# A change to a kernel

A Trainium2 kernel in raw Bass. Each change is traced through the code before it is run; then its result is given, and at the end why.

## The inputs

From the reference program:

~~~python
kernel_name = 'mk_adaln_ffn_d2_seqx_r4_22bd80'
~~~

The reference program's inputs, by name, type and shape:

~~~text
x: float32 [32, 64, 1024]
itok_B_0_15: int32 [32]
itok_B_3_7: int32 [32]
L0_cond_weights: float32 [16, 64, 64]
L0_ffn_lora_A: float32 [8, 16, 1024]
L0_ffn_lora_B: float32 [8, 1024, 16]
L0_ffn_W: float32 [1024, 1024]
L0_ffn_bias: float32 [1024]
L0_ffn_lora_weights: float32 [8]
L1_cond_A: float32 [8, 1024, 16]
L1_cond_B: float32 [8, 16, 1024]
L1_ffn_gate_codes: int32 [2752, 1024]
L1_ffn_gate_scales: float32 [2752, 16]
L1_ffn_up_codes: int32 [2752, 1024]
L1_ffn_up_scales: float32 [2752, 16]
L1_ffn_down_codes: int32 [1024, 2752]
L1_ffn_down_scales: float32 [1024, 43]
~~~

## The kernel

This version passes the check below. Parts that the changes do not touch are left out, as marked.

~~~python
from contextlib import ExitStack
import math
import numpy as np
import concourse.bass as bass
from concourse import mybir
F32 = mybir.dt.float32
F32R = mybir.dt.float32r
I32 = mybir.dt.int32
ALU = mybir.AluOpType
ACT = mybir.ActivationFunctionType
ds = bass.ds
NF4 = [-1.0, -0.6961928009986877, -0.5250730514526367, -0.39491748809814453, -0.28444138169288635,
       -0.18477343022833234, -0.09105003625154495, 0.0, 0.07958029955625534, 0.16093020141124725,
       0.24611230194568634, 0.33791524171829224, 0.44070982933044434, 0.5626170039176941,
       0.7229568362236023, 1.0]
U89 = (0.08134990185499191, -0.5712189078330994, -1.0950580886515127e-08)
U1011 = (0.0918029323220253, -0.6719170212745667, None)
L67 = (0.09120000153779984, -0.6382500529289246, 7.450580596923828e-09)
L45 = (0.09966795146465302, -0.6831132173538208, 2.9802322387695312e-08)
L23 = (0.1301555633544922, -0.7853841781616211, None)
L01 = (0.30380719900131226, -1.0, None)
U1213 = (0.12190717458724976, -1.0221762657165527, None)
U1415 = (0.2770431339740753, -3.155647039413452, None)
BASE = U1011
MERGES = [(U89, "max"), (L67, "min"), (L45, "min"), (L23, "min"), (L01, "min"), (U1213, "max"), (U1415, "max")]
COMBOS = len(MERGES)
NLINES = COMBOS + 1
def check_lines():
    def line(code, of):
        return np.float32(np.float64(code) * of[0] + of[1])
    for code, level in enumerate(NF4):
        t = max(np.float32(0.0), line(code, BASE))
        for of, op in MERGES:
            merged = line(code, of) if of[2] is None else np.float32(line(code, of) + np.float32(of[2]))
            t = max(t, merged) if op == "max" else min(t, merged)
        assert np.float32(level) == t
def adaln_ffn(nc, x, cond_id, adapter_id, cond_w, lora_a, lora_b, w0, bias0, lora_w, ad_a, ad_b,
              gate_codes, gate_scales, up_codes, up_scales, down_codes, down_scales, out):
    check_lines()
    SAMPLES, CH, D = x.shape
    P = 128
    ROWS = SAMPLES * CH
    NT = ROWS // P
    PER = P // CH
    DC = D // P
    HALF = 512
    NCOND = cond_w.shape[0]
    NAD, RANK, _ = ad_b.shape
    LORA_SCALE = 32 / lora_a.shape[1]
    HID = gate_codes.shape[0]
    BLK = D // gate_scales.shape[1]
    SB = gate_scales.shape[1]
    DSB = down_scales.shape[1]
    FULL = HID // P
    REM = HID - FULL * P
    TAIL = FULL
    NB = ROWS // HALF
    TPB = HALF // P
    ST = 12
    WD = 8
    WD_EARLY = 2
    IN = 4
    OS = 3
    CR = 4
    XS = 3
    RING = COMBOS - 2
    assert 2 * REM == P and BLK == 64 and RANK == 16 and NAD * RANK == P and FULL == 21 and NT == 16
    UNITS = [(kind, c) for c in range(12) for kind in "gu"]
    UNITS[-2:-2] = [("d", 0)]
    UNITS += [("d", 1)]
    PHASE_A_UNITS = len(UNITS)
    UNITS += [("d", 2)]
    BY_GROUP = [
# ... lines 74 to 80 left out
    GROUPS = [range(0, 3), range(3, 7), range(7, 11), range(11, 15), range(15, 19), range(19, 22)]
    FIRST = [2, 0, 0, 0, 0, 0]
    SPANS = [14, 16, 16, 15, 15, 0]
    NG = len(GROUPS)
    LAST = NT * (NG - 1)
    PLACE_A = {}
# ... lines 87 to 91 left out
    TURN_AT = {-1: PHASE_A_UNITS}
# ... lines 93 to 96 left out
    NU = len(UNITS)
    assert sorted(UNITS) == sorted([("t", TAIL)] + [(k, c) for c in range(FULL) for k in "gu"]
                                   + [("d", c) for c in range(FULL + 1)])
    GU_NO = [sum(k != "d" for k, _ in UNITS[:n]) for n in range(NU + 1)]
    D_NO = [sum(k == "d" for k, _ in UNITS[:n]) for n in range(NU + 1)]
    CODE_COUNT = [16 * sum(1 + (UNITS[m][1] == TAIL) for m in range(n % 2, n + 1, 2)) for n in range(NU)]
    UNIT_OF = {unit: n for n, unit in enumerate(UNITS)}
    GROUP_OF = {c: g for g, chunks in enumerate(GROUPS) for c in chunks}
    STEPS = COMBOS + 1
    STEPS_SETUP = 8
    STEPS_A = [13] * NT
    LEAD = 2
    LINES_AT = [STEPS_SETUP + LEAD + sum(STEPS_A[:t]) for t in range(NT + 1)]
    AHEAD = 0.8
    def steps_by(slot):
        at, done = -1.0, LINES_AT[NT] - LEAD
        for place, n in sorted(TURN_AT.items()):
            if place < 0:
                continue
            then, due = max(place - AHEAD, 0.0), STEPS * (n + 1)
            if slot <= then:
                return done + math.ceil((due - done) * (slot - at) / (then - at))
            at, done = then, due
        return done
    x_rows = x.rearrange("s c d -> (s c) d")
    out_rows = out.rearrange("s c d -> (s c) d")
    with ExitStack() as ctx:
        def sb(name, shape, dt, where=ctx):
            return where.enter_context(nc.sbuf_tensor(name, shape, dt))
        def sem(name):
            return ctx.enter_context(nc.semaphore(name))
        ident = sb("ident", [P, P], F32)
        one = sb("one", [P, 1], F32)
        d_scales = sb("d_scales", [P, DC, DSB], F32)
        gu_scales = sb("gu_scales", [P, FULL + 1, 2, SB], F32)
        mask = sb("mask", [P, SAMPLES], F32)
        ad_at = sb("ad_at", [P, DC, NAD, RANK], F32)
        ga_f = sb("ga_f", [P, 2, P], F32)
# ... lines 135 to 137 left out
        codes = sb("codes", [P, 2, D], I32)
        ring = sb("ring", [P, RING, D], F32)
        val = sb("val", [P, 3, D], F32)
        wt = sb("wt", [P, DC, P], F32)
        setup = ExitStack()
        la = sb("la", [P, D], F32, setup)
        ad_braw = sb("ad_braw", [P, D], F32, setup)
        w_late = [sb(f"w_stage{jc}", [P, DC, P], F32, setup) for jc in range(1, DC)]
        w_stage = [sb("w_stage0", [P, DC, P], F32, setup)] + w_late
        lbq = sb("lbq", [P, DC, P], F32, setup)
        setup.close()
        st_hi = sb("st_hi", [P, ST, 2, P], F32R)
        st_lo = sb("st_lo", [P, ST, 2, P], F32R)
        wd_early_hi = sb("wd_early_hi", [P, WD_EARLY, D], F32R)
# ... lines 152 to 167 left out
        part_ad = sb("part_ad", [P, 1], I32, phase_a)
        part_f = sb("part_f", [P, 1], F32, phase_a)
        phase_a.close()
        lb = wt.rearrange("p (n q) r -> p n (q r)", n=NAD)
        lbt_hi, la_hi = bx_hi[:, 0:D], bx_hi[:, D:2 * D]
        lbt_lo, la_lo = bx_lo[:, 0:D], bx_lo[:, D:2 * D]
        ad_araw = x1t[:, :, :]
# ... lines 175 to 180 left out
        ps_y = ctx.enter_context(nc.psum_tensor("ps_y", [P, D], F32))
        ps_z = ctx.enter_context(nc.psum_tensor("ps_z", [P, D], F32))
        ps_t = ctx.enter_context(nc.psum_tensor("ps_t", [P, D], F32))
        ps_gu = ctx.enter_context(nc.psum_tensor("ps_gu", [P, D], F32))
# ... lines 185 to 194 left out
        gu_scales_in = sem("gu_scales_in")
# ... lines 196 to 221 left out
        combo = sem("combo")
        scaled = sem("scaled")
        turned = sem("turned")
        evicted = sem("evicted")
        wd_lo_ready = sem("wd_lo_ready")
        tail_low = sem("tail_low")
        ga_mm = sem("ga_mm")
        ga_evac = sem("ga_evac")
# ... lines 230 to 241 left out
        bx_masked = sem("bx_masked")
# ... lines 243 to 252 left out
        def wait(eng, semaphore, count):
            if count > 0:
                eng.wait_ge(semaphore, count)
        def val_of(n):
            return val[:, n % 3, :]
        def wd_of(c, parts):
            early, late = parts
            slot = c % WD
            return early[:, slot, :] if slot < WD_EARLY else late[:, slot - WD_EARLY, :]
        WD_HI, WD_LO = (wd_early_hi, wd_late_hi), (wd_early_lo, wd_late_lo)
        def is_gu(n):
            return n is not None and UNITS[n][0] != "d"
        def left_over(t):
            return PLACE_A.get((t, 1), PLACE_A.get((t, 0)))
        def chunk_no(g, b, k):
            return NB * GROUPS[g].start + len(GROUPS[g]) * b + k
        def next_block(g, b):
            return (g, b + 1) if b < NB - 1 else (g + 1, 0)
        def gate_ups_at(g, b, s):
            g2, b2 = next_block(g, b)
            if g2 == NG:
                return []
            count = len(GROUPS[g2])
            return [(g2, b2, k) for k in range(count) if k * TPB // count == s]
        def last_reader(c):
            return GU_NO[UNIT_OF["t" if c == TAIL else "u", c]] + 1
        def ga_bank(n):
            return ps_gu[:, (GU_NO[n] % 2) * P:(GU_NO[n] % 2 + 1) * P] if n < PHASE_A_UNITS else ps_t[:, 0:P]
        def bx_bank(t):
            return ps_u[:, 0:P] if t < NT - 1 else ps_t[:, 0:P]
        block = ctx.enter_context(nc.Block())
        @block.sync
        def _(sp):
            def load_codes(n):
                kind, c = UNITS[n]
                slot, signal = n % 2, codes_in[n % 2]
                wait(sp, lines, NLINES * (n - 1))
                if kind == "d" and c == TAIL:
                    for half in range(2):
                        sp.dma_start(codes[:, slot, :].rearrange("p (t i) -> p t i", t=DC)[:, :, half * REM:(half + 1) * REM],
                                     down_codes.rearrange("(t p) i -> p t i", p=P)[:, :, c * P:HID]).then_inc(signal, 16)
                elif kind == "d":
                    sp.dma_start(codes[:, slot, :].rearrange("p (t i) -> p t i", t=DC),
                                 down_codes.rearrange("(t p) i -> p t i", p=P)[:, :, c * P:(c + 1) * P]
                                 ).then_inc(signal, 16)
                elif kind == "t":
                    for half, src in enumerate((gate_codes, up_codes)):
                        sp.dma_start(codes[half * REM:(half + 1) * REM, slot, :], src[c * P:HID, :]).then_inc(signal, 16)
                else:
                    src = gate_codes if kind == "g" else up_codes
                    sp.dma_start(codes[:, slot, :], src[c * P:(c + 1) * P, :]).then_inc(signal, 16)
            def load_x(t):
                slot = t % XS
                if t >= XS:
                    sp.wait_ge(x1t_mm, t - XS + 1)
                    sp.wait_ge(x1_out[slot], 16 * (t // XS))
                sp.dma_start(xs[:, slot, :], x_rows[t * P:(t + 1) * P, :]).then_inc(x_in[slot], 16)
            def start_out(b):
                sp.dma_start(out_rows[b * HALF:(b + 1) * HALF, :], bias0.partition_broadcast(HALF)
                             ).then_inc(bias_out[b], 16)
            def load_w(jc):
                sp.dma_start(w_stage[jc][:, :, :], w0.rearrange("(q p) j -> p q j", p=P)[:, :, jc * P:(jc + 1) * P]
                             ).then_inc(w_in[jc], 16)
# ... lines 316 to 330 left out
            start_out(0)
            n = 2
            for t in range(NT):
                while NLINES * (n - 1) <= LINES_AT[t] + STEPS_A[t] // 2:
                    load_codes(n)
                    n += 1
                if t + 2 < NT:
# ... lines 338 to 342 left out
            def read_back(t):
                place, before = t % RING, LAST + t - NT
                if t == 0:
                    sp.wait_ge(combo, COMBOS * NU)
                if t >= RING:
                    sp.wait_ge(sum_out[place], 16 * (t // RING))
                sp.wait_ge(acc_out[before % OS], 16 * (before // OS + 1))
                sp.dma_start(ring[:, place, :], out_rows[t * P:(t + 1) * P, :]).then_inc(back_in[place], 16)
            def store_sum(t):
                if t == NT - 1:
                    for h in range(2):
                        sp.wait_ge(out_sum, t + h + 1)
                        sp.dma_start(out_rows[t * P:(t + 1) * P, h * HALF:(h + 1) * HALF],
                                     ring[:, t % RING, h * HALF:(h + 1) * HALF]).then_inc(sum_out[t % RING], 16)
                else:
                    sp.wait_ge(out_sum, t + 1)
                    sp.dma_start(out_rows[t * P:(t + 1) * P, :], ring[:, t % RING, :]).then_inc(sum_out[t % RING], 16)
# ... lines 360 to 369 left out
        def _(pool):
# ... lines 371 to 377 left out
            pool.dma_start(cond_ids[:, :], cond_id.rearrange("(a s) -> a s", a=1)).then_inc(ids_in, 16)
            pool.dma_start(ad_ids[:, :], adapter_id.partition_broadcast(P)).then_inc(ad_ids_in, 16)
            for kind, src in enumerate((gate_scales, up_scales)):
                pool.dma_start(gu_scales[:, 0:FULL, kind, :],
                               src[0:FULL * P, :].rearrange("(c p) b -> p c b", p=P)).then_inc(gu_scales_in, 16)
                pool.dma_start(gu_scales[kind * REM:(kind + 1) * REM, FULL, 0, :], src[FULL * P:HID, :]
                               ).then_inc(gu_scales_in, 16)
            def load_conds(t):
                slot = t % CR
                wait(pool, y_mm, t - CR + 1)
                for half in range(PER):
                    cid = pool.value_load(cond_ids[0:1, PER * t + half:PER * t + half + 1], min_val=0, max_val=NCOND - 1)
                    pool.dma_start(cond_bd[half * CH:(half + 1) * CH, slot:slot + 1, half * CH:(half + 1) * CH],
                                   cond_w[ds(cid, 1), :, :].rearrange("a c e -> c a e")).then_inc(bd_in[slot], 16)
            def store_x1(t):
                pool.wait_ge(bias_out[t // TPB], 16)
                pool.wait_ge(x1_ready, 2 * (t + 1))
                pool.dma_start(out_rows[t * P:(t + 1) * P, :], xs[:, t % XS, :], accum_op=ALU.add
                               ).then_inc(x1_out[t % XS], 16)
# ... lines 397 to 424 left out
            def split_bx(t):
                hi, lo = bx_hi[:, t * P:(t + 1) * P], bx_lo[:, t * P:(t + 1) * P]
                pool.wait_ge(bx_masked, t + 1)
                pool.tensor_tensor(hi, bx_f[:, :], one[:, :].to_broadcast([P, P]), ALU.mult).then_inc(bx_step, 1)
                pool.wait_ge(bx_step, t + 1)
                pool.tensor_tensor(lo, bx_f[:, :], hi.bitcast(F32), ALU.subtract).then_inc(bx_split, 1)
# ... lines 431 to 452 left out
            def accumulate(slot):
                t, place = slot % NT, slot % OS
                pool.wait_ge(out_evac, slot + 1)
                if slot >= NT:
                    before = slot - NT
                    pool.wait_ge(acc_out[before % OS], 16 * (before // OS + 1))
                else:
                    pool.wait_ge(x1_out[t % XS], 16 * (t // XS + 1))
                pool.dma_start(out_rows[t * P:(t + 1) * P, :], staged[:, place, :], accum_op=ALU.add
                               ).then_inc(acc_out[place], 16)
# ... lines 463 to 470 left out
        def _(act):
# ... lines 472 to 474 left out
            def line(n, k):
                if n >= NU:
                    return
                if k == 0:
                    act.wait_ge(codes_in[n % 2], CODE_COUNT[n])
                    wait(act, turned, n - 2)
                    slope, offset, _ = BASE
                    act.activation(val_of(n), codes[:, n % 2, :], ACT.Relu, bias=offset, scale=slope).then_inc(lines, 1)
                else:
                    wait(act, combo, COMBOS * n + k - RING if k > RING else COMBOS * (n - 1) + (k + RING if k + RING <= COMBOS else k))
                    slope, offset, _ = MERGES[k - 1][0]
                    act.activation(ring[:, (k - 1) % RING, :], codes[:, n % 2, :], ACT.Identity, bias=offset, scale=slope
                                   ).then_inc(lines, 1)
            def some_lines(first, count):
                for j in range(first, first + count):
                    line(j // NLINES, j % NLINES)
            def evac_wt(n):
                m = GU_NO[n]
                act.wait_ge(turned, n + 1)
                wait(act, ga_mm, m)
                act.activation(wt[:, :, :], ps_t[:, :].rearrange("p (q i) -> p q i", q=DC), ACT.Copy
                               ).then_inc(evicted, 1)
            def evac_wd(n):
                c = UNITS[n][1]
                act.wait_ge(turned, n + 1)
                if c >= WD:
                    act.wait_ge(down_mm, NT * (GROUP_OF[c - WD] + 1))
                elif c >= WD_EARLY:
                    act.wait_ge(z_mm, 4 * NT)
                    act.wait_ge(x1_out[(NT - 1) % XS], 16 * (NT // XS + 1))
                if c == TAIL:
                    act.activation(wd_of(c, WD_LO), ps_t[:, :], ACT.Copy)
                    act.activation(wd_of(c, WD_HI)[0:REM, :], ps_t[0:REM, :], ACT.Copy).then_inc(evicted, 1)
                else:
                    act.activation(wd_of(c, WD_HI), ps_t[:, :], ACT.Copy).then_inc(evicted, 1)
            def evac_unit(n):
                if UNITS[n][0] == "d":
                    evac_wd(n)
                else:
                    evac_wt(n)
            def evac_ga(n):
                m = GU_NO[n]
                act.wait_ge(ga_mm, m + 1)
                wait(act, ga_split, m - 1)
                act.activation(ga_f[:, m % 2, :], ga_bank(n), ACT.Copy).then_inc(ga_evac, 1)
            def evac_y(t, part):
                qs = slice(part * DC // 2, (part + 1) * DC // 2)
                act.wait_ge(y_mm, t + 1)
                wait(act, z_mm, 4 * (t - 1) + 3 + part)
                act.activation(y_hi[:, qs, :].rearrange("p q t -> p (q t)"), ps_y[:, part * HALF:(part + 1) * HALF],
                               ACT.Copy).then_inc(y_hi_ready, 1)
            def evac_x1t(t):
                act.wait_ge(x1t_mm, t + 1)
                wait(act, bx_mm, t)
                act.activation(x1t[:, :, :].rearrange("p q t -> p (q t)"), ps_t[:, :], ACT.Copy
                               ).then_inc(x1t_ready, 1)
            def evac_w(jc):
                act.wait_ge(we_mm, jc + 1)
                act.activation(we_hi[:, jc, :], ps_w[jc % 2][:, :], ACT.Copy).then_inc(we_hi_ready, 1)
            act.wait_ge(lora_a_in, 16)
            act.activation(la_hi, la[:, :], ACT.Copy).then_inc(la_hi_ready, 1)
            act.wait_ge(setup_t, 1)
            act.activation(lbt_hi.rearrange("j (p q) -> j q p", q=DC),
                           ps_t[:, :].rearrange("j (q p) -> j q p", q=DC), ACT.Copy).then_inc(setup_evac, 1)
            some_lines(0, 2)
            at = 2
            for jc in range(DC):
                some_lines(at, 1)
                at += 1
                if jc == DC - 1:
                    evac_y(0, 0)
                    evac_y(0, 1)
                evac_w(jc)
                if jc == 4:
                    act.wait_ge(setup_t, 2)
                    act.wait_ge(ad_at_ready, 1)
                    act.activation(ad_bt[:, :, :].rearrange("p q t -> p (q t)"), ps_t[:, :], ACT.Copy
                                   ).then_inc(setup_evac, 1)
            assert at == LINES_AT[0]
            for t in range(NT):
                a, b, left = PLACE_A[t, 0], PLACE_A.get((t, 1)), left_over(t - 1)
                if t > 0:
# ... lines 557 to 573 left out
            def silu(g, b, k):
                q = chunk_no(g, b, k)
                act.wait_ge(gu_mm, q + 1)
                wait(act, in_lo_ready, q - 1)
                act.activation(inter[:, q % 2, :], ps_g[:, :], ACT.Silu).then_inc(silu_ready, 1)
            def inter_hi(g, b, k):
                q = chunk_no(g, b, k)
                act.wait_ge(inter_ready, q + 1)
                wait(act, down_mm, TPB * (NB * g + b - 1))
                act.activation(in_hi[:, b % 2, k, :], inter[:, q % 2, :], ACT.Copy).then_inc(in_hi_ready, 1)
            def evac_out(slot):
                act.wait_ge(down_mm, slot + 1)
                if slot < OS:
                    act.wait_ge(bx_mm, NT)
                else:
                    act.wait_ge(acc_out[slot % OS], 16 * (slot // OS))
                act.activation(staged[:, slot % OS, :], ps_o[slot % 2][:, :], ACT.Copy).then_inc(out_evac, 1)
# ... lines 591 to 600 left out
            for g in range(NG):
                for t in range(NT):
# ... lines 603 to 608 left out
                        silu(*work)
                    if before is not None:
                        evac_unit(before)
                    for work in works:
                        inter_hi(*work)
                    if 0 < slot <= LAST:
                        evac_out(slot - 1)
                    some_lines(at, steps // 2)
                    if before is not None and UNITS[before][0] != "d":
                        evac_ga(before)
                    some_lines(at + steps // 2, steps - steps // 2)
                    at += steps
        @block.vector
        def _(dve):
            def decode(j):
                n, op = j // STEPS, j % STEPS + 1
                if n >= NU:
                    return
                kind, c = UNITS[n]
                v = val_of(n)
                if op <= COMBOS:
                    (_, _, add), pick = MERGES[op - 1]
                    pick = ALU.max if pick == "max" else ALU.min
                    dve.wait_ge(lines, NLINES * n + op + 1)
                    if op > 1:
                        dve.wait_ge(combo, COMBOS * n + op - 1)
                    line = ring[:, (op - 1) % RING, :]
                    if add is None:
                        ins = dve.tensor_tensor(v, v, line, pick)
                    else:
                        ins = dve.scalar_tensor_tensor(out=v, in0=line, scalar=add, in1=v, op0=ALU.add, op1=pick)
                    ins.then_inc(combo, 1)
                    return
                dve.wait_ge(combo, COMBOS * (n + 1))
                if kind != "d":
                    if n == 0:
                        dve.wait_ge(gu_scales_in, 16 * 4)
                    v = v.rearrange("p (b j) -> p b j", j=BLK)
                    scales = gu_scales[:, c, "gu".find(kind) if kind != "t" else 0, :].unsqueeze(2).to_broadcast([P, SB, BLK])
                elif c == TAIL:
                    v = v.rearrange("p (t j) -> p t j", t=DC)
                    scales = d_scales[:, :, DSB - 1:DSB].to_broadcast([P, DC, P])
                else:
                    if c == 0:
                        dve.wait_ge(d_scales_in, 16)
                    v = v.rearrange("p (t b j) -> p t b j", t=DC, j=BLK)
                    scales = d_scales[:, :, 2 * c:2 * c + 2].unsqueeze(3).to_broadcast([P, DC, 2, BLK])
                dve.tensor_tensor(v, v, scales, ALU.mult).then_inc(scaled, 1)
            def some_steps(first, count):
                for j in range(first, first + count):
                    decode(j)
            def low_w(jc):
                dve.wait_ge(we_hi_ready, jc + 1)
                dve.tensor_tensor(we_lo[:, jc, :], ps_w[jc % 2][:, :], we_hi[:, jc, :].bitcast(F32), ALU.subtract
                                  ).then_inc(we_lo_ready, 1)
            def low_wd(n):
                c = UNITS[n][1]
                dve.wait_ge(evicted, n + 1)
                if WD_EARLY <= c < WD:
                    for k in range(XS):
                        dve.wait_ge(x1_out[k], 16 * len(range(k, NT, XS)))
                if c == TAIL:
                    dve.tensor_tensor(wd_of(c, WD_HI)[REM:P, :], ps_t[REM:P, :], wd_of(c, WD_LO)[REM:P, :].bitcast(F32),
                                      ALU.subtract).then_inc(tail_low, 1)
                    dve.wait_ge(tail_low, 1)
                    dve.tensor_scalar(wd_of(c, WD_LO)[REM:P, :], ps_t[REM:P, :], 0.0, None, ALU.mult
                                      ).then_inc(wd_lo_ready, 1)
                else:
                    dve.tensor_tensor(wd_of(c, WD_LO), ps_t[:, :], wd_of(c, WD_HI).bitcast(F32), ALU.subtract
                                      ).then_inc(wd_lo_ready, 1)
            def low_y(t, part):
                qs = slice(part * DC // 2, (part + 1) * DC // 2)
                dve.wait_ge(y_hi_ready, 2 * t + part + 1)
                dve.tensor_tensor(y_lo[:, qs, :].rearrange("p q t -> p (q t)"), ps_y[:, part * HALF:(part + 1) * HALF],
                                  y_hi[:, qs, :].bitcast(F32).rearrange("p q t -> p (q t)"), ALU.subtract
                                  ).then_inc(y_lo_ready, 1)
            def sum_x1(t, h):
                half = slice(h * HALF, (h + 1) * HALF)
                dve.wait_ge(z_mm, 4 * t + 2 * h + 2)
                dve.tensor_tensor(xs[:, t % XS, half], ps_z[:, half], xs[:, t % XS, half], ALU.add).then_inc(x1_ready, 1)
            def mask_bx(t):
                dve.wait_ge(bx_mm, t + 1)
                wait(dve, bx_split, t)
                dve.scalar_tensor_tensor(out=bx_f[:, :].rearrange("p (s c) -> p s c", c=CH),
                                         in0=bx_bank(t).rearrange("p (s c) -> p s c", c=CH), scalar=bias_x[:, 0:1],
                                         in1=mask[:, PER * t:PER * (t + 1)].unsqueeze(2).to_broadcast([P, PER, CH]),
                                         op0=ALU.add, op1=ALU.mult).then_inc(bx_masked, 1)
# ... lines 696 to 708 left out
                              ).then_inc(lora_lo_ready, 1)
            at = 0
            for jc in range(DC):
                some_steps(at, 1)
                at += 1
                if jc == DC - 1:
                    low_y(0, 0)
                    low_y(0, 1)
# ... lines 717 to 754 left out
            def product(g, b, k):
                q = chunk_no(g, b, k)
                dve.wait_ge(silu_ready, q + 1)
                dve.tensor_tensor(inter[:, q % 2, :], ps_u[:, :], inter[:, q % 2, :], ALU.mult
                                  ).then_inc(inter_ready, 1)
            def inter_lo(g, b, k):
                q = chunk_no(g, b, k)
                dve.wait_ge(in_hi_ready, q + 1)
                dve.tensor_tensor(in_lo[:, b % 2, k, :], inter[:, q % 2, :],
                                  in_hi[:, b % 2, k, :].bitcast(F32), ALU.subtract).then_inc(in_lo_ready, 1)
            def sum_out_rows(t, h=None):
                cols = slice(0, D) if h is None else slice(h * HALF, (h + 1) * HALF)
                dve.wait_ge(down_mm, LAST + t + 1 + (h or 0))
                dve.wait_ge(back_in[t % RING], 16 * (t // RING + 1))
                dve.tensor_tensor(ring[:, t % RING, cols], ps_o[t % 2][:, cols], ring[:, t % RING, cols], ALU.add
                                  ).then_inc(out_sum, 1)
# ... lines 771 to 794 left out
                        sum_out_rows(slot - 1 - LAST)
                    some_steps(at + 1, steps - 1)
                    at += steps
            assert at >= STEPS * NU
            sum_out_rows(NT - 1, 0)
            sum_out_rows(NT - 1, 1)
        @block.tensor
        def _(pe):
            def turn_w(jc):
                pe.wait_ge(w_in[jc], 16)
                wait(pe, we_lo_ready, jc - 1)
                for q in range(DC):
                    pe.matmul(ps_w[jc % 2][:, q * P:(q + 1) * P], w_stage[jc][:, q, :], ident[:, :],
                              start=q % 4 == 0, stop=False, is_transpose=True)
            def add_lora(jc):
                for h in range(2):
                    half = slice(h * HALF, (h + 1) * HALF)
                    for p, (a, b) in enumerate(((la_hi, lbt_hi), (la_hi, lbt_lo), (la_lo, lbt_hi))):
                        ins = pe.matmul(ps_w[jc % 2][:, half], a[:, jc * P:(jc + 1) * P], b[:, half],
                                        start=False, stop=p == 2)
                ins.then_inc(we_mm, 1)
            def cond_y(t):
                pe.wait_ge(x_in[t % XS], 16 * (t // XS + 1))
                pe.wait_ge(bd_in[t % CR], 16 * PER * (t // CR + 1))
                wait(pe, y_lo_ready, 2 * t)
                for jc in range(DC):
                    ins = pe.matmul(ps_y[:, jc * P:(jc + 1) * P], xs[:, t % XS, jc * P:(jc + 1) * P],
                                    cond_bd[:, t % CR, :], start=True, stop=True)
                ins.then_inc(y_mm, 1)
# ... lines 824 to 834 left out
                ins.then_inc(z_mm, 1)
            def turn_x1(t, turned_before):
                pe.wait_ge(x1_ready, 2 * (t + 1))
                wait(pe, evicted, turned_before)
                wait(pe, wd_lo_ready, D_NO[turned_before])
                for q in range(DC):
                    ins = pe.transpose(ps_t[:, q * P:(q + 1) * P], xs[:, t % XS, q * P:(q + 1) * P], ident[:, :])
                ins.then_inc(x1t_mm, 1)
            def adapter_bx(t):
                pe.wait_ge(x1t_ready, t + 1)
                pe.wait_ge(bias_ready, 1)
                wait(pe, bx_masked, t)
                for q in range(DC):
                    ins = pe.matmul(bx_bank(t), ad_bt[:, q, :], x1t[:, q, :], start=q == 0, stop=q == DC - 1)
                ins.then_inc(bx_mm, 1)
            def turn_unit(n, x1_turns):
                pe.wait_ge(scaled, n + 1)
                wait(pe, evicted, n)
                wait(pe, wd_lo_ready, D_NO[n])
                wait(pe, x1t_ready, x1_turns)
                if n >= PHASE_A_UNITS:
                    pe.wait_ge(bx_masked, NT)
                if n > PHASE_A_UNITS and UNITS[n - 1][0] != "d":
                    pe.wait_ge(ga_evac, GU_NO[n])
                if UNITS[n][0] == "d":
                    v = val_of(n).rearrange("o (q i) -> o q i", q=DC)
                else:
                    v = val_of(n).rearrange("i (p q) -> i q p", q=DC)
                for q in range(DC):
                    ins = pe.transpose(ps_t[:, q * P:(q + 1) * P], v[:, q, :], ident[:, :])
                ins.then_inc(turned, 1)
            def adapter_ga(n):
                m = GU_NO[n]
                pe.wait_ge(evicted, n + 1)
                wait(pe, ga_evac, m - 1)
                for q in range(DC):
                    ins = pe.matmul(ga_bank(n), ad_at[:, q, :, :].rearrange("p n r -> p (n r)"), wt[:, q, :],
                                    start=q == 0, stop=q == DC - 1)
                ins.then_inc(ga_mm, 1)
            pe.wait_ge(ident_ready, 2)
            turn_w(0)
# ... lines 876 to 883 left out
            for jc in range(2, DC):
                turn_w(jc)
                add_lora(jc)
                if jc == 3:
                    pe.wait_ge(ad_b_in, 16)
                    for q in range(DC):
                        ins = pe.transpose(ps_t[:, q * P:(q + 1) * P], ad_braw[:, q * P:(q + 1) * P], ident[:, :])
# ... lines 891 to 920 left out
            def gate_up(g, b, k):
                q, c = chunk_no(g, b, k), GROUPS[g][k]
                if b == 0:
                    pe.wait_ge(ga_split, last_reader(c))
                if g == 0:
                    pe.wait_ge(bx_split, TPB * (b + 1))
                wait(pe, silu_ready, q)
                wait(pe, inter_ready, q)
                cols = slice(b * HALF, (b + 1) * HALF)
                for m, ps in enumerate((ps_g, ps_u)):
                    for p, (w, v) in enumerate(((st_hi, bx_hi), (st_hi, bx_lo), (st_lo, bx_hi))):
                        ins = pe.matmul(ps, w[:, c % ST, m, :], v[:, cols], start=p == 0, stop=p == 2)
                ins.then_inc(gu_mm, 1)
            def down(g, t, ks, halves=(0, 1)):
                b, s, last = t // TPB, t % TPB, len(GROUPS[g]) - 1
                slot = NT * g + t
                if slot >= LAST + 2:
                    pe.wait_ge(out_evac, LAST)
                    pe.wait_ge(out_sum, slot - 1 - LAST)
                elif slot >= 2:
                    pe.wait_ge(out_evac, slot - 1)
                for k in ks:
                    c = GROUPS[g][k]
                    if s == 0:
                        pe.wait_ge(in_lo_ready, chunk_no(g, b, k) + 1)
                    if t == 0:
                        pe.wait_ge(wd_lo_ready, D_NO[UNIT_OF["d", c]] + 1)
                    passes = ((in_hi, WD_HI), (in_lo, WD_LO)) if c == TAIL else (
                        (in_hi, WD_HI), (in_hi, WD_LO), (in_lo, WD_HI))
                    for p, (v, w) in enumerate(passes):
                        for h in halves:
                            ins = pe.matmul(ps_o[slot % 2][:, h * HALF:(h + 1) * HALF],
                                            v[:, b % 2, k, s * P:(s + 1) * P], wd_of(c, w)[:, h * HALF:(h + 1) * HALF],
                                            start=k == 0 and p == 0, stop=k == last and p == len(passes) - 1)
                if last in ks:
                    ins.then_inc(down_mm, 1)
# ... lines 957 to 964 left out
            for g in range(NG):
                for t in range(NT):
# ... lines 967 to 970 left out
                            down(g, t, range(chunks), (h,))
                        continue
                    down(g, t, range(chunks - 1))
                    if before is not None and UNITS[before][0] != "d":
                        adapter_ga(before)
                    down(g, t, range(chunks - 1, chunks))
                    for work in gate_ups_at(g, t // TPB, t % TPB):
                        gate_up(*work)
                    if now is not None:
                        turn_unit(now, NT)
_INS = ["x", "itok_B_0_15", "itok_B_3_7", "L0_cond_weights", "L0_ffn_lora_A", "L0_ffn_lora_B", "L0_ffn_W",
        "L0_ffn_bias", "L0_ffn_lora_weights", "L1_cond_A", "L1_cond_B", "L1_ffn_gate_codes",
        "L1_ffn_gate_scales", "L1_ffn_up_codes", "L1_ffn_up_scales", "L1_ffn_down_codes", "L1_ffn_down_scales"]
def kernel(**inputs):
# ... lines 985 to 990 left out
    for name in _INS:
        a = _np.ascontiguousarray(inputs[name])
        arrays[f"in_{name}"] = a
        args.append(nc.dram_tensor(f"in_{name}", a.shape, _mybir.dt.from_np(a.dtype), kind="ExternalInput").ap())
    shape = inputs["x"].shape
    out = nc.dram_tensor("out", shape, _mybir.dt.float32, kind="ExternalOutput").ap()
# ... lines 997 to 1000 left out
~~~

## The check

Each version is built for the chip and then run in the instruction-level simulator with its race detector on. The run must end, and the outputs must be finite and agree with the reference within bounds. A version can fail by a data race, a semaphore race, a deadlock, NaN or inf, wrong values, a read of memory that it has not written, or a refusal by the build. The simulator fills memory that was never written with NaN and refuses most reads of bytes that still belong to an earlier tile.

## Change 1, to the kernel above

~~~diff
--- before.py
+++ after.py
@@ -44,6 +44,8 @@
     PER = P // CH
     DC = D // P
     HALF = 512
+    SQ = 32
+    PQ = P // SQ
     NCOND = cond_w.shape[0]
     NAD, RANK, _ = ad_b.shape
     LORA_SCALE = 32 / lora_a.shape[1]
@@ -63,7 +65,7 @@
     OS = 3
     CR = 4
     XS = 3
-    RING = COMBOS - 2
+    RING = COMBOS - 3
     assert 2 * REM == P and BLK == 64 and RANK == 16 and NAD * RANK == P and FULL == 21 and NT == 16
     UNITS = [(kind, c) for c in range(12) for kind in "gu"]
     UNITS[-2:-2] = [("d", 0)]
@@ -99,21 +101,31 @@
                                    + [("d", c) for c in range(FULL + 1)])
     GU_NO = [sum(k != "d" for k, _ in UNITS[:n]) for n in range(NU + 1)]
     D_NO = [sum(k == "d" for k, _ in UNITS[:n]) for n in range(NU + 1)]
-    CODE_COUNT = [16 * sum(1 + (UNITS[m][1] == TAIL) for m in range(n % 2, n + 1, 2)) for n in range(NU)]
+    PIECES = {"g": PQ, "u": PQ, "t": 2 * PQ, "d": 1}
+    CODE_COUNT = [16 * sum(2 if UNITS[m] == ("d", TAIL) else PIECES[UNITS[m][0]] for m in range(n % 2, n + 1, 2))
+                  for n in range(NU)]
     UNIT_OF = {unit: n for n, unit in enumerate(UNITS)}
     GROUP_OF = {c: g for g, chunks in enumerate(GROUPS) for c in chunks}
-    STEPS = COMBOS + 1
-    STEPS_SETUP = 8
-    STEPS_A = [13] * NT
+    STEP = [(n, op) for n, (kind, _) in enumerate(UNITS) for op in range(1, COMBOS + (2 if kind == "d" else 3))]
+    DONE = [sum(m < n for m, _ in STEP) for n in range(NU + 1)]
+    STEPS_SETUP = 9
+    STEPS_JC = [1] * (DC - 1) + [STEPS_SETUP - DC + 1]
+    STEPS_A = [14 + (t % 2 == 0) for t in range(NT)]
     LEAD = 2
-    LINES_AT = [STEPS_SETUP + LEAD + sum(STEPS_A[:t]) for t in range(NT + 1)]
+    SCALES_JC = 3
+    def lines_by(steps):
+        if steps >= len(STEP):
+            return NLINES * NU
+        n, op = STEP[steps]
+        return min(NLINES * n + min(op - 1, NLINES) + LEAD, NLINES * NU)
+    STEPS_AT = [STEPS_SETUP + sum(STEPS_A[:t]) for t in range(NT + 1)]
     AHEAD = 0.8
     def steps_by(slot):
-        at, done = -1.0, LINES_AT[NT] - LEAD
+        at, done = -1.0, STEPS_AT[NT]
         for place, n in sorted(TURN_AT.items()):
             if place < 0:
                 continue
-            then, due = max(place - AHEAD, 0.0), STEPS * (n + 1)
+            then, due = max(place - AHEAD, 0.0), DONE[n + 1]
             if slot <= then:
                 return done + math.ceil((due - done) * (slot - at) / (then - at))
             at, done = then, due
@@ -128,7 +140,7 @@
         ident = sb("ident", [P, P], F32)
         one = sb("one", [P, 1], F32)
         d_scales = sb("d_scales", [P, DC, DSB], F32)
-        gu_scales = sb("gu_scales", [P, FULL + 1, 2, SB], F32)
+        gu_scales = sb("gu_scales", [P, 2, FULL + 1, PQ, SB // PQ], F32)
         mask = sb("mask", [P, SAMPLES], F32)
         ad_at = sb("ad_at", [P, DC, NAD, RANK], F32)
         ga_f = sb("ga_f", [P, 2, P], F32)
@@ -145,6 +157,7 @@
         w_late = [sb(f"w_stage{jc}", [P, DC, P], F32, setup) for jc in range(1, DC)]
         w_stage = [sb("w_stage0", [P, DC, P], F32, setup)] + w_late
         lbq = sb("lbq", [P, DC, P], F32, setup)
+        scales_raw = sb("scales_raw", [P, 2, FULL + 1, SB], F32, setup)
         setup.close()
         st_hi = sb("st_hi", [P, ST, 2, P], F32R)
         st_lo = sb("st_lo", [P, ST, 2, P], F32R)
@@ -222,6 +235,9 @@
         combo = sem("combo")
         scaled = sem("scaled")
         turned = sem("turned")
+        gu_turned = sem("gu_turned")
+        scales_mm = sem("scales_mm")
+        scales_ready = sem("scales_ready")
         evicted = sem("evicted")
         wd_lo_ready = sem("wd_lo_ready")
         tail_low = sem("tail_low")
@@ -295,12 +311,19 @@
                     sp.dma_start(codes[:, slot, :].rearrange("p (t i) -> p t i", t=DC),
                                  down_codes.rearrange("(t p) i -> p t i", p=P)[:, :, c * P:(c + 1) * P]
                                  ).then_inc(signal, 16)
-                elif kind == "t":
-                    for half, src in enumerate((gate_codes, up_codes)):
-                        sp.dma_start(codes[half * REM:(half + 1) * REM, slot, :], src[c * P:HID, :]).then_inc(signal, 16)
                 else:
-                    src = gate_codes if kind == "g" else up_codes
-                    sp.dma_start(codes[:, slot, :], src[c * P:(c + 1) * P, :]).then_inc(signal, 16)
+                    quarter = D // PQ
+                    for a in range(PQ):
+                        part = codes[a * SQ:(a + 1) * SQ, slot, :].rearrange("p (i j) -> p i j", i=PQ)
+                        cols = slice(a * quarter, (a + 1) * quarter)
+                        if kind == "t":
+                            for half, src in enumerate((gate_codes, up_codes)):
+                                sp.dma_start(part[:, half * REM // SQ:(half + 1) * REM // SQ, :],
+                                             src[c * P:HID, cols].rearrange("(i p) j -> p i j", p=SQ)).then_inc(signal, 16)
+                        else:
+                            src = gate_codes if kind == "g" else up_codes
+                            sp.dma_start(part, src[c * P:(c + 1) * P, cols].rearrange("(i p) j -> p i j", p=SQ)
+                                         ).then_inc(signal, 16)
             def load_x(t):
                 slot = t % XS
                 if t >= XS:
@@ -331,7 +354,7 @@
             start_out(0)
             n = 2
             for t in range(NT):
-                while NLINES * (n - 1) <= LINES_AT[t] + STEPS_A[t] // 2:
+                while NLINES * (n - 1) <= lines_by(STEPS_AT[t] + STEPS_A[t] // 2):
                     load_codes(n)
                     n += 1
                 if t + 2 < NT:
@@ -378,9 +401,9 @@
             pool.dma_start(cond_ids[:, :], cond_id.rearrange("(a s) -> a s", a=1)).then_inc(ids_in, 16)
             pool.dma_start(ad_ids[:, :], adapter_id.partition_broadcast(P)).then_inc(ad_ids_in, 16)
             for kind, src in enumerate((gate_scales, up_scales)):
-                pool.dma_start(gu_scales[:, 0:FULL, kind, :],
+                pool.dma_start(scales_raw[:, kind, 0:FULL, :],
                                src[0:FULL * P, :].rearrange("(c p) b -> p c b", p=P)).then_inc(gu_scales_in, 16)
-                pool.dma_start(gu_scales[kind * REM:(kind + 1) * REM, FULL, 0, :], src[FULL * P:HID, :]
+                pool.dma_start(scales_raw[kind * REM:(kind + 1) * REM, 0, FULL, :], src[FULL * P:HID, :]
                                ).then_inc(gu_scales_in, 16)
             def load_conds(t):
                 slot = t % CR
@@ -477,7 +500,8 @@
                     return
                 if k == 0:
                     act.wait_ge(codes_in[n % 2], CODE_COUNT[n])
-                    wait(act, turned, n - 2)
+                    if n >= 3:
+                        wait(act, *((gu_turned, GU_NO[n - 2]) if is_gu(n - 3) else (turned, D_NO[n - 2])))
                     slope, offset, _ = BASE
                     act.activation(val_of(n), codes[:, n % 2, :], ACT.Relu, bias=offset, scale=slope).then_inc(lines, 1)
                 else:
@@ -486,17 +510,11 @@
                     act.activation(ring[:, (k - 1) % RING, :], codes[:, n % 2, :], ACT.Identity, bias=offset, scale=slope
                                    ).then_inc(lines, 1)
             def some_lines(first, count):
-                for j in range(first, first + count):
+                for j in range(lines_by(first), lines_by(first + count)):
                     line(j // NLINES, j % NLINES)
-            def evac_wt(n):
-                m = GU_NO[n]
-                act.wait_ge(turned, n + 1)
-                wait(act, ga_mm, m)
-                act.activation(wt[:, :, :], ps_t[:, :].rearrange("p (q i) -> p q i", q=DC), ACT.Copy
-                               ).then_inc(evicted, 1)
             def evac_wd(n):
                 c = UNITS[n][1]
-                act.wait_ge(turned, n + 1)
+                act.wait_ge(turned, D_NO[n] + 1)
                 if c >= WD:
                     act.wait_ge(down_mm, NT * (GROUP_OF[c - WD] + 1))
                 elif c >= WD_EARLY:
@@ -510,8 +528,6 @@
             def evac_unit(n):
                 if UNITS[n][0] == "d":
                     evac_wd(n)
-                else:
-                    evac_wt(n)
             def evac_ga(n):
                 m = GU_NO[n]
                 act.wait_ge(ga_mm, m + 1)
@@ -536,21 +552,28 @@
             act.wait_ge(setup_t, 1)
             act.activation(lbt_hi.rearrange("j (p q) -> j q p", q=DC),
                            ps_t[:, :].rearrange("j (q p) -> j q p", q=DC), ACT.Copy).then_inc(setup_evac, 1)
-            some_lines(0, 2)
-            at = 2
+            for j in range(lines_by(0)):
+                line(0, j)
+            at = 0
             for jc in range(DC):
-                some_lines(at, 1)
-                at += 1
+                some_lines(at, STEPS_JC[jc])
+                at += STEPS_JC[jc]
                 if jc == DC - 1:
                     evac_y(0, 0)
                     evac_y(0, 1)
                 evac_w(jc)
+                if jc == SCALES_JC:
+                    act.wait_ge(scales_mm, 1)
+                    act.activation(gu_scales[:, 0, :, :, :].rearrange("p c i b -> p (c i b)"),
+                                   ps_y[:, 0:(FULL + 1) * SB], ACT.Copy)
+                    act.activation(gu_scales[:, 1, 0:FULL, :, :].rearrange("p c i b -> p (c i b)"),
+                                   ps_y[:, HALF:HALF + FULL * SB], ACT.Copy).then_inc(scales_ready, 1)
                 if jc == 4:
                     act.wait_ge(setup_t, 2)
                     act.wait_ge(ad_at_ready, 1)
                     act.activation(ad_bt[:, :, :].rearrange("p q t -> p (q t)"), ps_t[:, :], ACT.Copy
                                    ).then_inc(setup_evac, 1)
-            assert at == LINES_AT[0]
+            assert at == STEPS_SETUP
             for t in range(NT):
                 a, b, left = PLACE_A[t, 0], PLACE_A.get((t, 1)), left_over(t - 1)
                 if t > 0:
@@ -609,21 +632,20 @@
                         silu(*work)
                     if before is not None:
                         evac_unit(before)
+                    if is_gu(before):
+                        evac_ga(before)
                     for work in works:
                         inter_hi(*work)
                     if 0 < slot <= LAST:
                         evac_out(slot - 1)
-                    some_lines(at, steps // 2)
-                    if before is not None and UNITS[before][0] != "d":
-                        evac_ga(before)
-                    some_lines(at + steps // 2, steps - steps // 2)
+                    some_lines(at, steps)
                     at += steps
         @block.vector
         def _(dve):
             def decode(j):
-                n, op = j // STEPS, j % STEPS + 1
-                if n >= NU:
+                if j >= len(STEP):
                     return
+                n, op = STEP[j]
                 kind, c = UNITS[n]
                 v = val_of(n)
                 if op <= COMBOS:
@@ -639,12 +661,20 @@
                         ins = dve.scalar_tensor_tensor(out=v, in0=line, scalar=add, in1=v, op0=ALU.add, op1=pick)
                     ins.then_inc(combo, 1)
                     return
+                if op == COMBOS + 2:
+                    m = GU_NO[n]
+                    dve.wait_ge(scaled, n + 1)
+                    wait(dve, ga_mm, m)
+                    quarters = v.rearrange("p (i j q) -> p q i j", i=PQ, q=DC)
+                    dve.transpose(wt[:, :, :].rearrange("p q (i j) -> p q i j", i=PQ), quarters).then_inc(gu_turned, 1)
+                    return
                 dve.wait_ge(combo, COMBOS * (n + 1))
                 if kind != "d":
                     if n == 0:
-                        dve.wait_ge(gu_scales_in, 16 * 4)
+                        dve.wait_ge(scales_ready, 1)
                     v = v.rearrange("p (b j) -> p b j", j=BLK)
-                    scales = gu_scales[:, c, "gu".find(kind) if kind != "t" else 0, :].unsqueeze(2).to_broadcast([P, SB, BLK])
+                    of = gu_scales[:, 1 if kind == "u" else 0, c, :, :].rearrange("p i b -> p (i b)")
+                    scales = of.unsqueeze(2).to_broadcast([P, SB, BLK])
                 elif c == TAIL:
                     v = v.rearrange("p (t j) -> p t j", t=DC)
                     scales = d_scales[:, :, DSB - 1:DSB].to_broadcast([P, DC, P])
@@ -663,7 +693,7 @@
                                   ).then_inc(we_lo_ready, 1)
             def low_wd(n):
                 c = UNITS[n][1]
-                dve.wait_ge(evicted, n + 1)
+                dve.wait_ge(evicted, D_NO[n] + 1)
                 if WD_EARLY <= c < WD:
                     for k in range(XS):
                         dve.wait_ge(x1_out[k], 16 * len(range(k, NT, XS)))
@@ -709,8 +739,8 @@
                               ).then_inc(lora_lo_ready, 1)
             at = 0
             for jc in range(DC):
-                some_steps(at, 1)
-                at += 1
+                some_steps(at, STEPS_JC[jc])
+                at += STEPS_JC[jc]
                 if jc == DC - 1:
                     low_y(0, 0)
                     low_y(0, 1)
@@ -795,7 +825,7 @@
                         sum_out_rows(slot - 1 - LAST)
                     some_steps(at + 1, steps - 1)
                     at += steps
-            assert at >= STEPS * NU
+            assert at >= len(STEP)
             sum_out_rows(NT - 1, 0)
             sum_out_rows(NT - 1, 1)
         @block.tensor
@@ -814,6 +844,7 @@
                                         start=False, stop=p == 2)
                 ins.then_inc(we_mm, 1)
             def cond_y(t):
+                pe.wait_ge(scales_ready, 1)
                 pe.wait_ge(x_in[t % XS], 16 * (t // XS + 1))
                 pe.wait_ge(bd_in[t % CR], 16 * PER * (t // CR + 1))
                 wait(pe, y_lo_ready, 2 * t)
@@ -835,7 +866,7 @@
                 ins.then_inc(z_mm, 1)
             def turn_x1(t, turned_before):
                 pe.wait_ge(x1_ready, 2 * (t + 1))
-                wait(pe, evicted, turned_before)
+                wait(pe, evicted, D_NO[turned_before])
                 wait(pe, wd_lo_ready, D_NO[turned_before])
                 for q in range(DC):
                     ins = pe.transpose(ps_t[:, q * P:(q + 1) * P], xs[:, t % XS, q * P:(q + 1) * P], ident[:, :])
@@ -847,26 +878,39 @@
                 for q in range(DC):
                     ins = pe.matmul(bx_bank(t), ad_bt[:, q, :], x1t[:, q, :], start=q == 0, stop=q == DC - 1)
                 ins.then_inc(bx_mm, 1)
+            def place_scales():
+                pe.wait_ge(gu_scales_in, 16 * 4)
+                for kind, chunks in ((0, FULL + 1), (1, FULL)):
+                    to = ps_y[:, kind * HALF:kind * HALF + chunks * SB].rearrange("p (c i b) -> p i c b", i=PQ, b=SB // PQ)
+                    for a in range(PQ):
+                        for i in range(PQ):
+                            ins = pe.matmul(to[a * SQ:(a + 1) * SQ, i, :, :], ident[:, i * SQ:(i + 1) * SQ],
+                                            scales_raw[:, kind, 0:chunks, a * PQ:(a + 1) * PQ], start=i == 0, stop=i == PQ - 1)
+                ins.then_inc(scales_mm, 1)
             def turn_unit(n, x1_turns):
+                if UNITS[n][0] != "d":
+                    return
                 pe.wait_ge(scaled, n + 1)
-                wait(pe, evicted, n)
+                wait(pe, evicted, D_NO[n])
                 wait(pe, wd_lo_ready, D_NO[n])
                 wait(pe, x1t_ready, x1_turns)
                 if n >= PHASE_A_UNITS:
                     pe.wait_ge(bx_masked, NT)
-                if n > PHASE_A_UNITS and UNITS[n - 1][0] != "d":
-                    pe.wait_ge(ga_evac, GU_NO[n])
-                if UNITS[n][0] == "d":
-                    v = val_of(n).rearrange("o (q i) -> o q i", q=DC)
-                else:
-                    v = val_of(n).rearrange("i (p q) -> i q p", q=DC)
+                if n > PHASE_A_UNITS:
+                    wait(pe, ga_evac, GU_NO[n])
+                v = val_of(n).rearrange("o (q i) -> o q i", q=DC)
                 for q in range(DC):
                     ins = pe.transpose(ps_t[:, q * P:(q + 1) * P], v[:, q, :], ident[:, :])
                 ins.then_inc(turned, 1)
             def adapter_ga(n):
                 m = GU_NO[n]
-                pe.wait_ge(evicted, n + 1)
+                pe.wait_ge(gu_turned, m + 1)
                 wait(pe, ga_evac, m - 1)
+                if n >= PHASE_A_UNITS:
+                    pe.wait_ge(bx_masked, NT)
+                    pe.wait_ge(evicted, D_NO[n])
+                    pe.wait_ge(wd_lo_ready, D_NO[n])
+                    wait(pe, ga_evac, m)
                 for q in range(DC):
                     ins = pe.matmul(ga_bank(n), ad_at[:, q, :, :].rearrange("p n r -> p (n r)"), wt[:, q, :],
                                     start=q == 0, stop=q == DC - 1)
@@ -884,6 +928,8 @@
             for jc in range(2, DC):
                 turn_w(jc)
                 add_lora(jc)
+                if jc == SCALES_JC - 1:
+                    place_scales()
                 if jc == 3:
                     pe.wait_ge(ad_b_in, 16)
                     for q in range(DC):
@@ -971,8 +1017,8 @@
                             down(g, t, range(chunks), (h,))
                         continue
                     down(g, t, range(chunks - 1))
-                    if before is not None and UNITS[before][0] != "d":
-                        adapter_ga(before)
+                    if is_gu(now):
+                        adapter_ga(now)
                     down(g, t, range(chunks - 1, chunks))
                     for work in gate_ups_at(g, t // TPB, t % TPB):
                         gate_up(*work)
~~~

### Trace

1. The hunks in order.
   - SQ=32 and PQ=4 are new.
   - RING goes from 5 to 4.
   - PIECES and CODE_COUNT set new counts for `codes_in`.
   - STEP, DONE, STEPS_AT and `lines_by` replace the fixed 8-step schedule. A "g", "u" or "t" unit has 9 steps and a "d" unit has 8.
   - `gu_scales` is reshaped. `scales_raw` is new in the setup region.
   - Semaphores `gu_turned`, `scales_mm` and `scales_ready` are new.
   - Code loads are split into column quarters. Scale DMAs go to `scales_raw`.
   - ACT loses `evac_wt` and gains two copies from ps_y. The waits on `turned` and `evicted` count d units only.
   - DVE gains step 9, a transpose from val into wt.
   - PE gains `place_scales`. `turn_unit` returns early for gu units. `adapter_ga` takes new waits and moves to `now`.

2. Does the new transpose give the old wt? The load puts row i*32+s, column a*256+j' at partition a*32+s, position i*256+j'. With j' = 8j+q, the view `"p (i j q) -> p q i j"` gives 32-wide runs of j. The Trainium skill's VectorE page says the engine transposes independent 32x32 blocks. So wt[a*32+j, q, i*32+s] = W[i*32+s, 8(a*32+j)+q]. The old view `"i (p q) -> i q p"` gave wt[p,q,i] = W[i,8p+q], with p = a*32+j. These are equal. Both operands have three free dims and lie in SBUF. The skill does not state a dtype limit for the DVE transpose.

3. Do the scales follow the new layout? `place_scales` uses `ident[:, i*SQ:(i+1)*SQ]` against `scales_raw[:, kind, 0:chunks, a*PQ:(a+1)*PQ]`. Output partition a*32+s, slot i, therefore holds raw row i*32+s, block a*4+b. Position i*256+b*64 of the codes has flattened block index i*4+b, which is what `"p i b -> p (i b)"` delivers. For the tail, gate rows are i=0,1 and up rows i=2,3, in both the codes and `scales_raw`. Kind 1, chunk 21 is never written, but chunks=21 there, so it is not read either.

4. Do the sixteen matmuls per kind clear one another? Kind 0 fills 352 columns of bank 0 of ps_y, and kind 1 fills 336 from column 512. For each a, `start=i == 0` clears the bank's bits in quadrant a only. Then i=1..3 write disjoint columns whose bits are clear, so they overwrite. The PSUM page's zero region is bank × quadrant, so a=1 leaves a=0 intact. Output starts of 0, 32, 64 and 96 are legal column tiles.

5. Who else touches ps_y then? ACT waits `scales_mm` 1 and copies both halves, with `scales_ready` on the second copy; ACT is a FIFO engine. `cond_y` opens with `pe.wait_ge(scales_ready, 1)`. PE issues `place_scales` at jc=2, and ACT reaches its copy after `evac_w(3)`, which needs `we_mm` 4, issued at PE's jc=3. No cycle appears, provided the first `cond_y(0)` call comes after jc=2. That call is in lines left out.

6. Code counts: a g unit has four DMAs, 64; t has eight, 128; d has one, 16; the tail d has two, 32. PIECES agrees. `load_codes(n)` still waits for lines 8(n-1), so slot n%2 has been read out.

7. Ring of 4: for k=1, slot 0 was last read by op 5 of unit n-1, and the formula gives 7(n-1)+5. For k=4 it gives 7(n-1)+4, and slot 3 was last used by op 4. For k=5 it gives 7n+1. All are right. In the sum phase, `read_back(t)` waits `sum_out[t%4]` at 16*(t//4). The loop that interleaves it with `store_sum` is left out (lines 360-369).

8. Lines: `lines_by(0)`=2, `lines_by(7)`=9, `lines_by(8)`=10, `lines_by(9)`=10. DVE op k of unit n needs 8n+k+1 lines, exactly `lines_by` of that step. Line j=9 is unit 1, k=1, and waits combo 5, which DVE finishes at jc=4. For val, unit n waits GU_NO[n-2] on `gu_turned`, or D_NO[n-2] on `turned`; either count includes unit n-3.

9. wt: step 9 waits `scaled` n+1 and `ga_mm` m, so the previous matmuls have read wt. `adapter_ga` waits `gu_turned` m+1. wt is also `lb` in setup. Unit 0 is transposed at step 8, in DVE's jc=7, later than the whole lora chain that ends in `lora_lo_ready`. Little doubt remains here.

10. The removed `evac_wt` carried ordering for ps_t. `turn_unit` for gu no longer waits `x1t_ready`, and `turn_x1(t)` now waits only `x1_ready`, `evicted` D_NO and `wd_lo_ready`. Can `turn_x1(t)` overwrite ps_t before `evac_x1t(t-1)`? `adapter_bx(t-1)` waits `x1t_ready` t. If it precedes `turn_x1(t)` on PE, the read is closed. The phase A order is in lines 891-920, left out, so this remains conditional.

11. Could DVE block in phase A? Transpose of unit 1 is step 17, the ninth of t=0's fifteen, and waits `ga_mm` 1. `left_over` suggests a unit's matmul may fall into t+1. DVE would stop there before later work of t=0, such as `low_y` of tile 1. Whether PE needs that work before `adapter_ga(0)` depends on the unseen lines. Formerly this wait sat on ACT, so DVE was freer. This is the weakest place.

12. Phase A supply: 24 gu units and 2 d units make 24*9+16=232 steps. STEPS_SETUP 9 plus 8*(15+14)=232 gives 241, as far ahead by about one unit as the old 216 against 208. At t=8 the start has 125 steps: 13 units plus unit 13's scale, with its transpose the first step of t=8. That is nearly the same pace.

13. Main loop: `adapter_ga(now)` comes before the last chunk of `down` and before `gate_up`. DVE finishes unit `now` within that slot, since due is place-0.8. Does DVE's `product` in that slot need this slot's gate_ups? In the old code ACT ran `silu` of its works before `evac_unit(before)`, and PE needed that eviction before its own gate_ups. The works must therefore lag a slot, or the old code would hang. `evac_out(slot-1)` needs `down` of slot-1 and otherwise only earlier work: `bx_mm` NT or an earlier `acc_out`. No cycle follows.

14. ps_t in the main phase: for n≥26, `adapter_ga` waits `bx_masked` NT, `evicted` D_NO[n], `wd_lo_ready` and `ga_evac` m; a d unit after 26 waits `ga_evac` GU_NO[n]. Every pair sharing the bank is ordered. `low_wd` reads `evicted` D_NO[n]+1, matching the new count.

15. `scales_raw` takes 2816 bytes per partition after `lbq`, over bytes later tensors reuse; which ones is left out. It is last read at PE's jc=2. The freed ring row gives 4096 bytes, so space is not tightened by the printed lines.

16. Weighing: the layout algebra, counts, ring and main loop all close. The riskiest new access is DVE's write of wt, closed by `wait(dve, ga_mm, m)` and `pe.wait_ge(gu_turned, m + 1)`. What remains is a phase A hang through step 17, or a race on ps_t or on the bytes of `scales_raw`, each resting on unseen lines. The forecast is a pass, with deadlock as the main alternative.

Verdict before the run: it passes the check (chance of passing: 62 in 100).

### Result

The version failed with a data race.

~~~text
PsumBankConflict: PSUM bank conflict (core 0): Activation READ(ps_gu) and the earlier PE WRITE(ps_gu) both use PSUM bank 6, partitions 0-31, and nothing orders them: the earlier instruction is PE instruction #260 and engine Activation is only synchronized with PE instructions through #240.
Prior Instruction I-6259 :  PE Matmult out=[dt.float32@ps_gu_set+128:[[1024, 128], [1, 128]]] in=[dt.float32@wt_set+896:[[1024, 128], [1, 128]], dt.float32@ad_at_set+896:[[1024, 128], [1, 128]]] start_tensor_calc=False stop_tensor_calc=True tile_size=(128, 128) tile_position=(0, 0)  update:S[ga_mm]++1
Current Instruction I-1569 : ACT Activation wait:S[ga_mm]>=1 out=[dt.float32@ga_f_set:[[256, 128], [1, 128]]] in=[dt.float32@ps_gu_set:[[1024, 128], [1, 128]], 0, 1, 0] func=ActivationFunctionType.Copy  update:S[ga_evac]++1
~~~

## Trying a fix

The message sets ACT's read of ps_gu, `evac_ga` of m=0 after `ga_mm` 1, against PE's #260, a write at ps_gu+128, which is m=1. Both column ranges lie in bank 6. `adapter_ga` waits only `ga_evac` m-1, which protects its own columns. Formerly `evicted` n+1 from `evac_wt`, behind the earlier `evac_ga` in ACT's queue (likely placed so in the left-out lines), held the write back; replacing it by `gu_turned` from DVE set the fault off. The repair must finish the previous evacuation first: `ga_evac` m in every call. Two other orders likely leaned on ACT's queue: the first `gate_up` write, likely of that bank, and `turn_x1`'s overwrite of ps_t. Explicit counts of `ga_evac` and `x1t_ready` close those.

~~~diff
--- before.py
+++ after.py
@@ -867,4 +867,5 @@
             def turn_x1(t, turned_before):
                 pe.wait_ge(x1_ready, 2 * (t + 1))
+                wait(pe, x1t_ready, t)
                 wait(pe, evicted, D_NO[turned_before])
                 wait(pe, wd_lo_ready, D_NO[turned_before])
@@ -906,10 +907,9 @@
                 m = GU_NO[n]
                 pe.wait_ge(gu_turned, m + 1)
-                wait(pe, ga_evac, m - 1)
+                wait(pe, ga_evac, m)
                 if n >= PHASE_A_UNITS:
                     pe.wait_ge(bx_masked, NT)
                     pe.wait_ge(evicted, D_NO[n])
                     pe.wait_ge(wd_lo_ready, D_NO[n])
-                    wait(pe, ga_evac, m)
                 for q in range(DC):
                     ins = pe.matmul(ga_bank(n), ad_at[:, q, :, :].rearrange("p n r -> p (n r)"), wt[:, q, :],
@@ -971,4 +971,5 @@
                 if g == 0:
                     pe.wait_ge(bx_split, TPB * (b + 1))
+                    pe.wait_ge(ga_evac, GU_NO[PHASE_A_UNITS])
                 wait(pe, silu_ready, q)
                 wait(pe, inter_ready, q)
~~~

With `ga_evac` m, the write of m=1 follows the read of m=0, and so on for all units sharing the bank. The other two waits name reads that must precede the overwrites anyway, so they should close no cycle. The main risk is a phase A deadlock: DVE's transposes now stand behind `ga_mm`, and `ga_mm` behind ACT's evacuations, in an order set by left-out lines. A second hidden race is possible. A pass is somewhat more likely. Chance of passing: 62 in 100.

The patched version passed the check.

The pass confirms that `ga_evac` m clears the conflict without a hang; the version was not run on a chip. That wait cures the fault: one unit's matmuls can no longer overlap the previous unit's copy out of the same bank, which is the overlap that the rule forbids. The waits in `turn_x1` and `gate_up` rest on guesses at left-out lines, and no run tested either alone, so neither is shown to be needed.

## Why change 1 failed

The rule is the one on the Trainium skill's PSUM page: two engines are kept apart by bank and quadrant, disjoint columns included. Alternating between two 128-column slices therefore gives no second buffer against a reader on another engine, since both slices take only 1 KiB of one 2 KiB bank.

Before the change, `pe.wait_ge(evicted, n + 1)` covered the weak count `m - 1`, because `evac_wt(n)` ran on ACT, likely queued behind the previous `evac_ga`. A chip would be harmed when the two accesses overlap: error 1004 and wrong data.

The trace in hindsight. No step looked at the phase A banks of `ga_bank`. Step 9 gave `gu_turned` m+1 and `ga_mm` m as the protection of `wt`, which holds, but passed over `wait(pe, ga_evac, m - 1)`, the next line of `adapter_ga`. Step 10 saw that `evac_wt` carried ordering, yet asked only about `ps_t`. Step 14 checked only n≥26, where the wait for m was already present. Step 16 then left `ps_gu` out of what remained. Multiplying P=128 by 4 bytes gives 512 per slice, and m=1 gives a wait of count 0; both could be had from printed lines.

Step 11's hang did not appear when the patched version ran to its end. Step 10's `turn_x1` question is now closed by an explicit `x1t_ready` wait, so the pass does not tell whether the left-out order already answered it. The recounted arithmetic of steps 4, 6, 7, 8, 12 and 15 holds.

To carry over. When a change moves a PSUM evacuation off an engine, list every ordering the removed wait supplied, and check whether the column slices a `% 2` index alternates between lie in one 2 KiB bank and share a 32-partition quadrant; if they do and the reader is on another engine, the writer must wait for the previous reader, not the one before it.
